# A change to a kernel

A Trainium2 kernel in Tile for eight cores. Each change is traced through the code before it is run; then its result is given, and at the end why.

## The inputs

From the reference program:

~~~python
kernel_name = 'mk_hybrid_d1_jaxref_r8_2a3c00'
~~~

The reference program's inputs, by name, type and shape, before any split over the cores:

~~~text
L0_attn_a_x: bfloat16 [8, 512, 128]
L0_attn_a_w_qkv: bfloat16 [384, 128]
L0_attn_a_w_proj: bfloat16 [128, 128]
L0_attn_a_b_proj: bfloat16 [128]
L0_attn_b_W_in: bfloat16 [772, 128]
L0_attn_b_conv_w: bfloat16 [512, 4]
L0_attn_b_conv_b: bfloat16 [512]
L0_attn_b_dt_bias: bfloat16 [4]
L0_attn_b_A_log: bfloat16 [4]
L0_attn_b_D: bfloat16 [4]
L0_attn_b_norm_w: bfloat16 [256]
L0_attn_b_W_out: bfloat16 [128, 256]
L0_ffn_scale: bfloat16 [128]
L0_ffn_gate_w: bfloat16 [16, 128]
L0_ffn_gate_b: bfloat16 [16]
L0_ffn_mlp1_w: bfloat16 [16, 256, 128]
L0_ffn_mlp1_b: bfloat16 [16, 256]
L0_ffn_mlp2_w: bfloat16 [16, 128, 128]
L0_ffn_mlp2_b: bfloat16 [16, 128]
~~~

## The kernel

This version passes the check below.

~~~python
import math
from concourse.libnrt import PhysicalAddress, get_dma_mask_from_physical, logical_to_physical_core_id
from concourse import bass, mybir
F32 = mybir.dt.float32
BF16 = mybir.dt.bfloat16
F16 = mybir.dt.float16
AF = mybir.ActivationFunctionType
OP = mybir.AluOpType
AX = mybir.AxisListType
ALPHA = 1.702
LIMIT = 7.0
EPS = 1e-5
NE = 16
SILU_CAP = ALPHA * LIMIT / (1.0 + math.exp(-ALPHA * LIMIT))
def input_shard_spec():
    return {"L0_attn_a_x": (("core_a", "core_b", "hbm"), None, None)}
def kernel(tc, ins, outs):
    nc = tc.nc
    pe, dve, act, pool, sp = nc.tensor, nc.vector, nc.scalar, nc.gpsimd, nc.sync
    out = outs[0]
    with (
        tc.tile_pool(name="sb", bufs=1) as sb,
        tc.tile_pool(name="wk", bufs=3) as wk,
        tc.tile_pool(name="ps", bufs=8, space=bass.MemoryType.PSUM) as pp,
    ):
        def S(shape, dt, name):
            return sb.tile(shape, dt, name=name, tag=name)
        def P(shape, dt=F32):
            return pp.tile(shape, dt, name="ps", tag="ps")
        x = ins["L0_attn_a_x"][0]
        x_nat = S([128, 4, 128], BF16, "x_nat")
        for a, eng in ((0, sp), (1, act)):
            eng.dma_start(out=x_nat[:, 2 * a : 2 * a + 2, :], in_=x[256 * a : 256 * a + 256].rearrange("(c s) e -> s c e", s=128))
        wqkv = S([128, 3, 128], BF16, "wqkv")
        sp.dma_start(out=wqkv[:], in_=ins["L0_attn_a_w_qkv"].rearrange("(t h) e -> h t e", t=3))
        wproj = S([128, 128], BF16, "wproj")
        act.preload_act_table_set("natural_log_exp_and_others")
        act.dma_start(out=wproj[:], in_=ins["L0_attn_a_w_proj"][:, :])
        x_pj = S([128, 4, 128], BF16, "x_pj")
        sp.dma_start(out=x_pj[:], in_=x.rearrange("(p j) e -> p j e", j=4))
        w2 = S([128, 8, 2, 128], BF16, "w2")
        for a in range(2):
            sp.dma_start(out=w2[64 * a : 64 * a + 64, :, :, :],
                         in_=ins["L0_ffn_mlp2_w"][8 * a : 8 * a + 8].rearrange("k (h b) i -> h k b i", b=2))
        def bcast_load(name, n, eng):
            t = S([128, n], BF16, "bc_" + name)
            eng.dma_start(out=t[:], in_=ins[name][:].partition_broadcast(128))
            return t
        def row_load(name, n, eng, dt=BF16):
            t = S([1, n], BF16, "row_" + name)
            eng.dma_start(out=t[:], in_=ins[name][:].unsqueeze(0))
            return t
        bproj = bcast_load("L0_attn_a_b_proj", 128, sp)
        gatew = S([NE, 128], BF16, "gatew")
        sp.dma_start(out=gatew[:], in_=ins["L0_ffn_gate_w"][:, :])
        fscale = S([128, 1], BF16, "fscale")
        sp.dma_start(out=fscale[:], in_=ins["L0_ffn_scale"][:].unsqueeze(1))
        gateb = row_load("L0_ffn_gate_b", NE, sp)
        w1 = S([128, NE, 128], BF16, "w1")
        sp.dma_start(out=w1[:], in_=ins["L0_ffn_mlp1_w"].rearrange("e (i two) h -> i e two h", two=2)[:, :, 0, :])
        b1r = S([NE, 256], BF16, "b1r")
        sp.dma_start(out=b1r[:], in_=ins["L0_ffn_mlp1_b"][:, :])
        b2 = S([NE, 128], BF16, "b2")
        sp.dma_start(out=b2[:], in_=ins["L0_ffn_mlp2_b"][:, :])
        win = S([128, 6, 128], BF16, "win")
        sp.dma_start(out=win[:], in_=ins["L0_attn_b_W_in"][0:768, :].rearrange("(t c) d -> c t d", c=128))
        windt = S([4, 128], BF16, "windt")
        sp.dma_start(out=windt[:], in_=ins["L0_attn_b_W_in"][768:772, :])
        convw = S([128, 512, 4], BF16, "convw")
        sp.dma_start(out=convw[:].rearrange("p c w -> p (c w)"),
                     in_=ins["L0_attn_b_conv_w"].rearrange("c w -> (c w)").partition_broadcast(128))
        convbr = bcast_load("L0_attn_b_conv_b", 512, sp)
        convbc = S([128, 4], BF16, "convbc")
        sp.dma_start(out=convbc[:], in_=ins["L0_attn_b_conv_b"].rearrange("(t c) -> c t", c=128))
        dtb = row_load("L0_attn_b_dt_bias", 4, sp)
        alog = bcast_load("L0_attn_b_A_log", 4, sp)
        dvec = bcast_load("L0_attn_b_D", 4, sp)
        normw = S([128, 2], BF16, "normw")
        sp.dma_start(out=normw[:], in_=ins["L0_attn_b_norm_w"].rearrange("(t c) -> c t", c=128))
        wout = S([128, 256], BF16, "wout")
        sp.dma_start(out=wout[:], in_=ins["L0_attn_b_W_out"][:, :])
        ident = S([128, 128], BF16, "ident")
        pool.memset(ident[:], 0.0)
        pool.affine_select(out=ident[:], in_=ident[:], compare_op=OP.not_equal, fill=1.0, base=0,
                           pattern=[[-1, 128]], channel_multiplier=1)
        identh = S([128, 128], F16, "identh")
        ones = S([128, 128], BF16, "ones")
        dve.memset(ones[:], 1.0)
        onesh = S([128, 128], F16, "onesh")
        pool.memset(onesh[:], 1.0)
        eps = S([128, 2], F32, "eps")
        dve.memset(eps[:, 0:1], EPS * EPS / (1.0 + EPS))
        dve.memset(eps[:, 1:2], EPS)
        zero3 = S([128, 515], F16, "uT")
        uT = zero3
        pool.memset(uT[:, 0:3], 0.0)
        upper = S([128, 128], BF16, "upper")
        pool.memset(upper[:], 1.0)
        pool.affine_select(out=upper[:], in_=upper[:], compare_op=OP.is_ge, fill=0.0, base=0,
                           pattern=[[1, 128]], channel_multiplier=-1)
        slow = S([128, 128], BF16, "slow")
        pool.memset(slow[:], 1.0)
        pool.affine_select(out=slow[:], in_=slow[:], compare_op=OP.is_gt, fill=0.0, base=0,
                           pattern=[[-1, 128]], channel_multiplier=1)
        mhalf = S([128, 4], F32, "mhalf")
        pool.memset(mhalf[:], -0.5)
        junk = S([128, 512], BF16, "junk")
        dve.memset(junk[:], 1.0)
        def warm(n, cols=512):
            w_ps = P([128, 512])
            for _ in range(n):
                pe.matmul(w_ps[:, 0:cols], junk[:, 0:128], junk[:, 0:cols], start=True, stop=True)
        def tr8(src, dt, idt):
            t_ps = P([128, 8, 128], dt)
            for e in range(8):
                pe.transpose(t_ps[:, e, :], src(e), idt[:])
            return t_ps
        def norm_head(emit, xin, nm, eps_i, next_set, half_done, filler=None, first=2, heat=None, filler0=None, between=None):
            mv = S([128, 4, 2], F32, nm + "_mv")
            st = S([128, 4, 6], F32, nm + "_st")
            r = S([128, 4], F32, nm + "_r")
            t = S([128, 4, 128], F16, nm + "_t")
            tT_ps = [P([128, 2, 128], F16) for _ in range(2)]
            ln = S([128, 4], F32, nm + "_ln")
            heat_ps = P([128, 4, 128]) if heat else None
            def bn(j):
                dve.bn_stats(st[:, j, :], xin[:, j, :])
            def rstd_half(a):
                for j in (2 * a, 2 * a + 1):
                    dve.bn_aggr(mv[:, j, :], st[:, j, :])
                act.activation(ln[:, 2 * a : 2 * a + 2], mv[:, 2 * a : 2 * a + 2, 1], AF.Ln, bias=eps[:, eps_i : eps_i + 1])
                act.activation(r[:, 2 * a : 2 * a + 2], ln[:, 2 * a : 2 * a + 2], AF.Exp, scale=-0.5)
            emit(0)
            emit(1)
            bn(0)
            emit(2)
            bn(1)
            rstd_half(0)
            if filler0 is not None:
                filler0()
            emit(3)
            bn(2)
            bn(3)
            rstd_half(1)
            if filler is not None:
                filler()
            act.preload_act_table_set(next_set)
            for j in range(4):
                dve.tensor_scalar(t[:, j, :], xin[:, j, :], mv[:, j, 0:1], r[:, j : j + 1], OP.subtract, OP.mult)
                pe.transpose(tT_ps[j // 2][:, j % 2, :], t[:, j, :], identh[:])
                if j == 1 and between is not None:
                    between()
                if heat:
                    for _ in range(heat[j]):
                        pe.matmul(heat_ps[:], junk[:, 0:128], t[:, j, :].unsqueeze(1).to_broadcast([128, 4, 128]),
                                  start=True, stop=True)
                if j == first:
                    half_done(0, tT_ps[0])
            half_done(1, tT_ps[1])
            return mv, r
        def lnexp(out_t, v, bias, scale, name):
            l = S(list(out_t.shape), F32, name + "_l")
            act.activation(l[:], v, AF.Ln, bias=bias, scale=scale)
            act.activation(out_t[:], l[:], AF.Exp, scale=-0.5)
        SETA = "natural_log_exp_and_others"
        SETS = "silu_and_others"
        order = tc.manual_schedule(engines={mybir.EngineType.PE, mybir.EngineType.Activation, mybir.EngineType.DVE})
        order.__enter__()
        warm(6)
        mv = S([128, 4, 2], F32, "a_mv")
        st = S([128, 4, 6], F32, "a_st")
        rln = S([128, 4], F32, "a_ln")
        rstd = S([128, 4], F32, "a_r")
        for a in range(2):
            hs = slice(2 * a, 2 * a + 2)
            for j in (2 * a, 2 * a + 1):
                dve.bn_stats(st[:, j, :], x_nat[:, j, :])
            for j in (2 * a, 2 * a + 1):
                dve.bn_aggr(mv[:, j, :], st[:, j, :])
            act.activation(rln[:, hs], mv[:, hs, 1], AF.Ln, bias=eps[:, 1:2])
            act.activation(rstd[:, hs], rln[:, hs], AF.Exp, scale=-0.5)
        dve.tensor_copy(identh[:], ident[:])
        m_ps = P([128, 128])
        pe.matmul(m_ps[:], wqkv[:, 0, :], wqkv[:, 1, :], start=True, stop=True)
        m_sb = S([128, 128], F16, "m_sb")
        act.mul(m_sb[:], m_ps[:], 1.0 / math.sqrt(8.0))
        h = S([128, 4, 128], F16, "h")
        hT_ps = [P([128, 256], F16) for _ in range(2)]
        wvp_ps = P([128, 2, 128], BF16)
        for j in range(4):
            dve.tensor_scalar(h[:, j, :], x_nat[:, j, :], mv[:, j, 0:1], rstd[:, j : j + 1], OP.subtract, OP.mult)
            pe.transpose(hT_ps[j // 2][:, (j % 2) * 128 : (j % 2) * 128 + 128], h[:, j, :], identh[:])
            if j < 2:
                pe.transpose(wvp_ps[:, j, :], wproj[:] if j else wqkv[:, 2, :], ident[:])
        hT = S([128, 512], F16, "hT")
        for a in range(2):
            dve.tensor_copy(hT[:, 256 * a : 256 * a + 256], hT_ps[a][:])
        warm(1)
        wvp = S([128, 2, 128], BF16, "wvp")
        act.copy(wvp[:], wvp_ps[:])
        w2T = S([128, NE, 128], BF16, "w2T")
        def w2tr(half):
            return tr8(lambda n: w2[:, 4 * half + n // 2, n % 2, :], BF16, ident)
        def w2ev(half, ps):
            o = w2T[:].rearrange("i (a k) (b h) -> i a (k b) h", a=2, b=2)[:, :, 8 * half : 8 * half + 8, :]
            act.copy(o.rearrange("i a m h -> i m a h"), ps[:].rearrange("i m (a h) -> i m a h", a=2))
        aT = S([128, 512], F16, "aT")
        for i in range(2):
            a_ps = P([128, 256])
            pe.matmul(a_ps[:], m_sb[:], hT[:, 256 * i : 256 * i + 256], start=True, stop=True)
            if i == 0:
                act.copy(aT[:, 0:256], a_ps[:])
            else:
                dve.tensor_copy(aT[:, 256:512], a_ps[:])
        w2a = w2tr(0)
        w2ev(0, w2a)
        x_rb = S([128, 4, 128], F32, "x_rb")
        pool.tensor_tensor(x_rb[:], x_pj[:], bproj[:].unsqueeze(1).to_broadcast([128, 4, 128]), OP.add)
        nmx = S([128, 4], F32, "nmx")
        ssum = S([128, 4], F32, "ssum")
        rsum = S([128, 4], F32, "rsum")
        p_sb = S([128, 4, 512], F16, "p_sb")
        wpn = S([128, 4, 128], F16, "wpn")
        s_ps = []
        for j in range(4):
            sp_ = P([128, 512])
            pe.matmul(sp_[:], aT[:, j * 128 : (j + 1) * 128], hT[:], start=True, stop=True)
            s_ps.append(sp_)
            if j == 1:
                v_ps = P([128, 4, 128])
                for j in range(4):
                    pe.matmul(v_ps[:, j, :], hT[:, j * 128 : (j + 1) * 128], wvp[:, 0, :], start=(j == 0), stop=(j == 3),
                              skip_group_check=True)
        w1T = S([128, NE, 128], BF16, "w1T")
        warm(3)
        w2b = w2tr(1)
        v = S([128, 4, 128], BF16, "v")
        for j in range(4):
            dve.reduce_max(nmx[:, j : j + 1], s_ps[j][:], axis=AX.X, negate=True)
            act.activation(p_sb[:, j, :], s_ps[j][:], AF.Exp, bias=nmx[:, j : j + 1], accum_out=ssum[:, j : j + 1])
        z_sb = S([128, 4, 4, 128], BF16, "z_sb")
        y_ps = [P([128, 2, 128]) for _ in range(2)]
        def zmm(j):
            z_ps = P([128, 4, 128])
            for kb in range(4):
                pe.matmul(z_ps[:, kb, :], p_sb[:, j, kb * 128 : (kb + 1) * 128], wpn[:, j, :], start=(kb == 0), stop=(kb == 3),
                          skip_group_check=True)
            return z_ps
        def ymm(j):
            for kb in range(4):
                pe.matmul(y_ps[j // 2][:, j % 2, :], v[:, kb, :], z_sb[:, j, kb, :], start=(j % 2 == 0 and kb == 0),
                          stop=(j % 2 == 1 and kb == 3), skip_group_check=True)
        dve.reciprocal(rsum[:, 0:2], ssum[:, 0:2])
        dve.tensor_scalar_mul(wpn[:, 0, :], wvp[:, 1, :], rsum[:, 0:1])
        dve.tensor_scalar_mul(wpn[:, 1, :], wvp[:, 1, :], rsum[:, 1:2])
        for j in (2, 3):
            dve.reciprocal(rsum[:, j : j + 1], ssum[:, j : j + 1])
            dve.tensor_scalar_mul(wpn[:, j, :], wvp[:, 1, :], rsum[:, j : j + 1])
        zp = [zmm(j) for j in range(4)]
        act.copy(z_sb[:, 0, :, :], zp[0][:])
        act.copy(v[:], v_ps[:])
        act.copy(z_sb[:, 1, :, :], zp[1][:])
        dve.tensor_copy(z_sb[:, 2, :, :], zp[2][:])
        dve.tensor_copy(z_sb[:, 3, :, :], zp[3][:])
        w1a = tr8(lambda e: w1[:, e, :], BF16, ident)
        for j in (0, 2, 1, 3):
            ymm(j)
        w1b = tr8(lambda e: w1[:, 8 + e, :], BF16, ident)
        act.copy(w1T[:, 0:8, :], w1a[:])
        w2ev(1, w2b)
        fsc = S([128, 1], F32, "fsc")
        pool.tensor_scalar(fsc[:], fscale[:], (1.0 + EPS) ** -0.5, 1.0, OP.mult, OP.mult)
        b1e = S([NE, 128], BF16, "b1e")
        pool.tensor_scalar(b1e[:], b1r[:].rearrange("e (i two) -> e i two", two=2)[:, :, 0], 1.0, 1.0, OP.mult, OP.mult)
        b2s = S([NE, 128], F16, "b2s")
        pool.tensor_scalar(b2s[:].rearrange("e (b h) -> e h b", b=2), b2[:].rearrange("e (h b) -> e h b", b=2), ALPHA / 8.0, 1.0, OP.mult, OP.mult)
        winT = S([128, 8, 128], BF16, "winT")
        gb_ps = P([128, 2, NE], BF16)
        pe.transpose(gb_ps[:, 0, :], gatew[:], ident[0:NE, 0:NE])
        pe.transpose(gb_ps[:, 1, :], b1e[:], ident[0:NE, 0:NE])
        gwT = S([128, NE], BF16, "gwT")
        b1T = S([128, NE], F32, "b1T")
        act.copy(gwT[:], gb_ps[:, 0, :])
        act.mul(b1T[:], gb_ps[:, 1, :], ALPHA)
        wxbc_ps = P([128, 4, 128], BF16)
        for i in range(4):
            pe.transpose(wxbc_ps[:, i, :], win[:, 2 + i, :], ident[:])
        wdt = S([128, 4], BF16, "wdt")
        nega = S([128, 4], F32, "nega")
        warm(1)
        act.copy(winT[:, 2:3, :], wxbc_ps[:, 0:1, :])
        x1 = S([128, 4, 128], F32, "x1")
        def emit_x1(j):
            dve.tensor_tensor(x1[:, j, :], y_ps[j // 2][:, j % 2, :], x_rb[:, j, :], OP.add)
        wz = winT[:, 0:2, :].rearrange("d a c -> d (a c)")
        wxbc = winT[:, 2:6, :].rearrange("d a c -> d (a c)")
        wc = S([128, 4, 512], F16, "wc")
        woT = S([128, 2, 128], BF16, "woT")
        convb128 = S([128, 256], F16, "convb128")
        nw = S([128, 2], F32, "nw")
        di = S([128, 4, 128], BF16, "di")
        dv = S([128, 4], F32, "dv")
        cbc = S([128, 4], F32, "cbc")
        def upper_experts(lo, hi):
            dve.tensor_copy(w1T[:, lo:hi, :], w1b[:, lo - 8 : hi - 8, :])
        def mid_weights():
            act.copy(winT[:, 3:6, :], wxbc_ps[:, 1:4, :])
        def pool_weights():
            for w in range(4):
                pool.tensor_tensor(wc[:, w, :], wxbc, convw[:, :, w], OP.mult)
            pool.tensor_scalar(convb128[:], convbr[:, 0:256], 1.0 / 128.0, 1.0, OP.mult, OP.mult)
            pool.tensor_copy(nw[:], normw[:])
            pool.tensor_copy(cbc[:], convbc[:])
            pool.tensor_copy(dv[:], dvec[:])
            for hh in range(4):
                pool.tensor_scalar(di[:, hh, :], ident[:], dv[:, hh : hh + 1], 1.0, OP.mult, OP.mult)
        def ffn(emit, xin, nm, xout, after_base, last_set, filler=None, mid=None, heat=None, pool_rows=(), pool_muls=(), first_row=6, after_muls=None, filler0=None, hot=0, upper=None):
            tT = S([128, 4, 128], F16, nm + "tT")
            s = S([128, NE, 512], F16, nm + "s")
            lg = P([128, 4, NE])
            pe.matmul(lg[:], ones[0:1, :], gateb[:].unsqueeze(1).to_broadcast([1, 4, NE]), start=True, stop=False,
                      skip_group_check=True)
            NSPLIT = 2
            if hot:
                warm(hot)
            def hid_half(e, a):
                h_ps = P([128, 256])
                pe.matmul(h_ps[:], w1T[:, e, :], tT[:, 2 * a : 2 * a + 2, :], start=True, stop=True)
                act.activation(s[:, e, 256 * a : 256 * a + 256], h_ps[:], AF.Silu, bias=b1T[:, e : e + 1], scale=ALPHA)
            def logits(a):
                for j in (2 * a, 2 * a + 1):
                    pe.matmul(lg[:, j, :], tT[:, j, :], gwT[:], start=False, stop=(j == 3), skip_group_check=True)
            def half_done(a, tT_ps):
                if a == 0:
                    dve.tensor_scalar_mul(tT[:, 0:2, :], tT_ps[:], fsc[:, 0:1])
                    for e in range(NSPLIT):
                        hid_half(e, 0)
                    logits(0)
                else:
                    dve.tensor_scalar_mul(tT[:, 2:4, :], tT_ps[:], fsc[:, 0:1])
                    logits(1)
                    hid_half(0, 1)
            mv, r1 = norm_head(emit, xin, nm, 0, SETS, half_done, None, first=3, heat=heat, filler0=filler0,
                           between=upper and (lambda: upper(8, 10)))
            b1p = S([128, 4], F32, nm + "b1p")
            nmb = S([128, 4], F32, nm + "nmb")
            base = S([128, 4, 128], F32, nm + "base")
            pool.tensor_scalar(b1p[:], r1[:], 1.0, 1.0, OP.mult, OP.add)
            pool.tensor_tensor(nmb[:], mv[:, :, 0], r1[:], OP.mult)
            pool.tensor_scalar(nmb[:], nmb[:], -1.0, 1.0, OP.mult, OP.mult)
            for j in range(4):
                pool.tensor_scalar(base[:, j, :], xin[:, j, :], b1p[:, j : j + 1], nmb[:, j : j + 1], OP.mult, OP.add)
            def hid(e):
                h_ps = P([128, 512])
                pe.matmul(h_ps[:], w1T[:, e, :], tT[:].rearrange("p j e -> p (j e)"), start=True, stop=True)
                act.activation(s[:, e, :], h_ps[:], AF.Silu, bias=b1T[:, e : e + 1], scale=ALPHA)
            def clamp(e, n):
                dve.tensor_scalar_min(s[:, e : e + n, :], s[:, e : e + n, :], SILU_CAP)
            v8 = S([128, 4, 8], F32, nm + "v8")
            for j in range(4):
                dve.max(v8[:, j, :], lg[:, j, :])
            z = S([128, 4, NE], F32, nm + "z")
            dve.tensor_tensor(z[:], lg[:], v8[:, :, 0:1].to_broadcast([128, 4, NE]), OP.subtract)
            th = S([128, 4, NE], F32, nm + "th")
            act.activation(th[:], z[:], AF.Tanh, scale=0.5)
            mask = S([128, 4, NE], F32, nm + "mask")
            dve.tensor_tensor(mask[:], lg[:], v8[:, :, 3:4].to_broadcast([128, 4, NE]), OP.is_ge)
            if upper is not None:
                upper(10, 14)
            for e in range(1, NSPLIT):
                hid_half(e, 1)
            for e in range(NSPLIT, 9):
                hid(e)
            if mid is not None:
                mid()
            den = S([128, 4, NE], F32, nm + "den")
            dve.tensor_scalar(den[:], th[:], -1.0, 1.0, OP.mult, OP.add)
            if upper is not None:
                upper(14, 16)
            dve.reciprocal(den[:], den[:])
            em = S([128, 4, NE], F16, nm + "em")
            dve.scalar_tensor_tensor(em[:], den[:], -0.5, mask[:], OP.add, OP.mult)
            sm = S([128, 4], F32, nm + "sm")
            rs = S([128, 4], F32, nm + "rs")
            acc = [P([128, 2, 128]) for _ in range(2)]
            FROM = first_row
            def route(e, n=2):
                r_ps = P([128, 2, 512], F16)
                for i in range(n):
                    for j in range(4):
                        pe.transpose(r_ps[:, i, j * 128 : (j + 1) * 128], em[:, j, e + i : e + i + 1].to_broadcast([128, 128]),
                                     identh[:])
                return r_ps[:, 0:n, :]
            sws = S([128, NE, 512], F16, "sws")
            def mul(e, n, rows):
                dve.tensor_tensor(sws[:, e : e + n, :], s[:, e : e + n, :], rows, OP.mult)
            def down(e, half):
                for k in range(2):
                    j = 2 * half + k
                    pe.matmul(acc[half][:, k, :], sws[:, e, j * 128 : (j + 1) * 128], w2T[:, e, :], start=False,
                              stop=(e == NE - 1 and k == 1), skip_group_check=True)
            def down2(e):
                for i in range(2):
                    down(e + i, 0)
                    down(e + i, 1)
            rT_ps = P([NE, 512], F16)
            for j in range(4):
                pe.transpose(rT_ps[:, j * 128 : (j + 1) * 128], em[:, j, :], identh[:])
            rT = S([NE, 512], F16, nm + "rT")
            rb = S([128, NE - FROM, 512], F16, nm + "rb")
            def rows(e, n):
                return rb[:, e - FROM : e - FROM + n, :]
            r0 = route(0)
            r2 = route(2)
            clamp(0, 2)
            dve.tensor_copy(rT[:], rT_ps[:])
            for e in range(FROM, NE):
                (pool if e in pool_rows else sp).dma_start(out=rb[:, e - FROM, :], in_=rT[e : e + 1, :].unsqueeze(1).to_broadcast([1, 128, 512]))
            after_base()
            hid(9)
            for j in range(4):
                pe.matmul(acc[j // 2][:, j % 2, :], rT[:, j * 128 : (j + 1) * 128], b2s[:], start=(j % 2 == 0), stop=False,
                          skip_group_check=True)
            clamp(2, 2)
            mul(0, 2, r0)
            dve.reduce_sum(sm[:], em[:], axis=AX.X)
            hid(10)
            r4 = route(4)
            clamp(4, 2)
            mul(2, 2, r2)
            dve.tensor_scalar_mul(sm[:], sm[:], ALPHA / 8.0)
            r6 = route(6, 1) if FROM == 7 else None
            hid(11)
            down2(0)
            clamp(6, 2)
            mul(4, 2, r4)
            dve.reciprocal(rs[:], sm[:])
            hid(12)
            hid(13)
            down2(2)
            clamp(8, 2)
            def downs(*es):
                for e in es:
                    down(e, 0)
                    down(e, 1)
            def gate(e):
                if e in pool_muls:
                    pool.tensor_tensor(sws[:, e, :], s[:, e, :], rows(e, 1)[:, 0, :], OP.mult)
                else:
                    mul(e, 1, rows(e, 1))
            if r6 is not None:
                mul(6, 1, r6)
            for e in range(FROM, 8):
                gate(e)
            hid(14)
            hid(15)
            act.preload_act_table_set(last_set)
            downs(4, 5)
            gate(8)
            downs(6)
            clamp(10, 2)
            gate(9)
            gate(10)
            downs(7, 9)
            for e in (11, 12, 13, 14):
                clamp(e + 1, 1)
                gate(e)
                if e == 11:
                    downs(8, 11)
                elif e == 12:
                    downs(12)
                else:
                    if e == 13:
                        down(10, 0)
                    down(e, 0)
            if after_muls is not None:
                after_muls()
            for half in range(2):
                cols = slice(256 * half, 256 * half + 256)
                dve.tensor_tensor(sws[:, 15, cols], s[:, 15, cols], rb[:, 15 - FROM, cols], OP.mult)
                if half == 1:
                    for e in (10, 13, 14):
                        down(e, 1)
                down(15, half)
            def emit_out(j):
                dve.scalar_tensor_tensor(
                    xout[:, j, :].rearrange("p (h b) -> p b h", b=2), acc[j // 2][:, j % 2, :].rearrange("p (b h) -> p b h", b=2),
                    rs[:, j : j + 1], base[:, j, :].rearrange("p (h b) -> p b h", b=2), OP.mult, OP.add)
            return emit_out
        x2 = S([128, 4, 128], F32, "x2")
        emit_x2 = ffn(emit_x1, x1, "f1", x2, pool_weights, SETA, heat=(1, 1, 0, 0), pool_muls=(8, 10, 12), first_row=7, filler0=mid_weights, upper=upper_experts)
        zo_ps = P([128, 4, 128], BF16)
        for i in range(4):
            pe.transpose(zo_ps[:, i, :], win[:, i, :] if i < 2 else wout[:, 128 * (i - 2) : 128 * (i - 1)], ident[:])
        wdt_ps = P([128, 4], BF16)
        pe.transpose(wdt_ps[:], windt[:], ident[0:4, 0:4])
        act.activation(nega[:], alog[:], AF.Exp)
        act.copy(wdt[:], wdt_ps[:])
        warm(4)
        uTj = uT[:, 3:515].rearrange("d (p j) -> d j p", j=4)
        def u_done(a, u_ps):
            if a == 0:
                dve.tensor_copy(uTj[:, 0:2, :], u_ps[:])
            else:
                dve.tensor_copy(uTj[:, 2:4, :], u_ps[:])
        x_pss = [P([128, 2, 256]) for _ in range(2)]
        for x_ps in x_pss:
            for k in range(2):
                pe.matmul(x_ps[:, k, :], onesh[:], convb128[:], start=(k == 0), stop=False, skip_group_check=True)
        dt_ps = P([128, 4, 4])
        pe.matmul(dt_ps[:], ones[0:1, :], dtb[:].unsqueeze(1).to_broadcast([1, 4, 4]), start=True, stop=False, skip_group_check=True)
        norm_head(emit_x2, x2, "m", 1, "softplus", u_done, first=3)
        act.copy(winT[:, 0:2, :], zo_ps[:, 0:2, :])
        act.copy(winT[:, 6:8, :], zo_ps[:, 2:4, :])
        for t in range(2):
            pool.tensor_scalar(woT[:, t, :], winT[:, 6 + t, :], nw[:, t : t + 1], 1.0, OP.mult, OP.mult)
        warm(2)
        for c in range(4):
            pe.matmul(dt_ps[:, c, :], uT[:, 3 + 128 * c : 131 + 128 * c], wdt[:], start=False, stop=(c == 3),
                      skip_group_check=True)
        dt = S([128, 4, 4], F32, "dt")
        act.activation(dt[:], dt_ps[:], AF.Softplus)
        act.preload_act_table_set(SETA)
        dtab = S([128, 16], BF16, "dtab")
        dve.tensor_tensor(dtab[:].rearrange("s (c h) -> s c h", c=4), dt[:], nega[:].unsqueeze(1).to_broadcast([128, 4, 4]), OP.mult)
        def taps(b_ps, t, ws):
            for w in ws:
                pe.matmul(b_ps[:], wc[:, w, t * 128 : (t + 1) * 128], uT[:, w : w + 512], start=(w == 0), stop=(w == 3))
        PAIRS = [(0, 1), (0, 2), (0, 3), (1, 2), (1, 3), (2, 3)]
        efac = S([128, 9, 4], F32, "efac")
        def decays():
            cum_ps = P([128, 9, 4])
            def mm(lo, hi, l, c, start, stop):
                pe.matmul(cum_ps[:, lo:hi, :], l[:], dtab[:, 4 * c : 4 * c + 4].unsqueeze(1).to_broadcast([128, hi - lo, 4]),
                          start=start, stop=stop, skip_group_check=True)
            for c in range(1, 4):
                mm(c - 1, c, upper, c, c == 1, False)
            mm(3, 6, slow, 0, False, False)
            mm(6, 8, slow, 1, False, False)
            mm(8, 9, slow, 2, False, False)
            mm(4, 6, ones, 1, False, False)
            mm(5, 6, ones, 2, False, False)
            mm(7, 8, ones, 2, False, True)
            act.activation(efac[:], cum_ps[:], AF.Exp, scale=-1.0)
        ud = S([128, 16, 128], BF16, "ud")
        def make_ud(c, eng):
            eng.tensor_tensor(
                ud[:, 4 * c : 4 * c + 4, :], upper[:].unsqueeze(1).to_broadcast([128, 4, 128]),
                dtab[:, 4 * c : 4 * c + 4].unsqueeze(2).to_broadcast([128, 4, 128]), OP.mult)
        ell = S([128, 4, 4, 128], BF16, "ell")
        def seg(c):
            sg = P([128, 4, 128])
            pe.matmul(sg[:], slow[:], ud[:, 4 * c : 4 * c + 4, :], start=True, stop=True)
            act.activation(ell[:, c, :, :], sg[:], AF.Exp, scale=-1.0)
        def xproj(c):
            x_ps = x_pss[c // 2]
            for k in range(2):
                for w in range(4):
                    t0 = 128 * (c + k) + w
                    pe.matmul(x_ps[:, k, :], uT[:, t0 : t0 + 128], wc[:, w, 0:256], start=False, stop=(k == 1 and w == 3),
                              skip_group_check=True)
            return x_ps
        def zproj(c):
            z_ps = P([128, 2, 256])
            for k in range(2):
                pe.matmul(z_ps[:, k, :], uT[:, 3 + 128 * (c + k) : 131 + 128 * (c + k)], wz, start=(k == 0),
                          stop=(k == 1), skip_group_check=True)
            return z_ps
        make_ud(3, pool)
        for c in range(3):
            make_ud(c, dve)
        b_ps = P([128, 512])
        c_ps = P([128, 512])
        taps(b_ps, 2, range(3))
        decays()
        seg(0)
        taps(b_ps, 2, range(3, 4))
        seg(1)
        seg(3)
        seg(2)
        act.preload_act_table_set(SETS)
        x0_ps = xproj(0)
        taps(c_ps, 3, range(4))
        x2_ps = xproj(2)
        for c in (0, 1, 3, 2):
            dve.tensor_tensor(ell[:, c, :, :], ell[:, c, :, :], upper[:].unsqueeze(1).to_broadcast([128, 4, 128]), OP.mult)
        wfac = S([128, 6, 4], F32, "wfac")
        pool.tensor_tensor(wfac[:, 0:3, :], efac[:, 3:6, :], dt[:, 0:1, :].to_broadcast([128, 3, 4]), OP.mult)
        pool.tensor_tensor(wfac[:, 3:5, :], efac[:, 6:8, :], dt[:, 1:2, :].to_broadcast([128, 2, 4]), OP.mult)
        pool.tensor_tensor(wfac[:, 5, :], efac[:, 8, :], dt[:, 2, :], OP.mult)
        xb = S([128, 4, 256], BF16, "xb")
        sz = S([128, 4, 256], BF16, "sz")
        bT = S([128, 512], BF16, "bT")
        cT = S([128, 512], BF16, "cT")
        act.activation(xb[:, 0:2, :], x0_ps[:], AF.Silu)
        act.activation(bT[:], b_ps[:], AF.Silu, bias=cbc[:, 2:3])
        act.activation(cT[:], c_ps[:], AF.Silu, bias=cbc[:, 3:4])
        act.activation(xb[:, 2:4, :], x2_ps[:], AF.Silu)
        z0_ps = zproj(0)
        act.activation(sz[:, 0:2, :], z0_ps[:], AF.Silu)
        z2_ps = zproj(2)
        wm = S([128, 4, 4, 128], BF16, "wm")
        dtx = S([128, 4, 4, 64], BF16, "dtx")
        xst = S([128, 6, 4, 64], BF16, "xst")
        gT = S([128, 2, 512], BF16, "gT")
        g2T = S([128, 2, 512], BF16, "g2T")
        def xh(c):
            return xb[:, c, :].rearrange("s (h p) -> s h p", h=4)
        def wide(v):
            return v.unsqueeze(2).to_broadcast([128, 4, 64])
        for i in (0, 1, 3, 2, 4, 5):
            pool.tensor_tensor(xst[:, i, :, :], xh(PAIRS[i][0]), wide(wfac[:, i, :]), OP.mult)
        def make_dtx(c):
            dve.tensor_tensor(dtx[:, c, :, :], xh(c), wide(dt[:, c, :]), OP.mult)
        make_dtx(0)
        make_dtx(1)
        y_ps = [P([128, 2, 4, 64]) for _ in range(2)]
        yi_sb = S([128, 4, 4, 64], BF16, "yi_sb")
        def skip(c, start):
            for hh in range(4):
                pe.matmul(y_ps[c // 2][:, c % 2, hh, :], di[:, hh, :], xb[:, c, hh * 64 : hh * 64 + 64],
                          start=(start and hh == 0), stop=False, skip_group_check=True)
        skip(0, True)
        skip(1, False)
        gm = S([128, 4, 128], BF16, "gm")
        goff = S([128, 6, 128], BF16, "goff")
        gt_ps = [P([128, 2, 128]) for _ in range(2)]
        for c in range(4):
            pe.matmul(gt_ps[c // 2][:, c % 2, :], bT[:, 128 * c : 128 * c + 128], cT[:, 128 * c : 128 * c + 128], start=(c % 2 == 0),
                      stop=(c % 2 == 1), skip_group_check=True)
        dve.tensor_copy(gm[:, 0:2, :], gt_ps[0][:])
        go_ps = P([128, 3, 128])
        pe.matmul(go_ps[:], bT[:, 0:128], cT[:, 128:512], start=True, stop=True)
        go2_ps = P([128, 3, 128])
        pe.matmul(go2_ps[:, 0:2, :], bT[:, 128:256], cT[:, 256:512], start=True, stop=False, skip_group_check=True)
        pe.matmul(go2_ps[:, 2, :], bT[:, 256:384], cT[:, 384:512], start=False, stop=True, skip_group_check=True)
        skip(2, True)
        skip(3, False)
        act.copy(goff[:, 0:3, :], go_ps[:])
        act.copy(goff[:, 3:6, :], go2_ps[:])
        act.activation(sz[:, 2:4, :], z2_ps[:], AF.Silu)
        act.copy(gm[:, 2:4, :], gt_ps[1][:])
        def inter_mm(c):
            yi_ps = P([128, 4, 64])
            ids = [i for i, p in enumerate(PAIRS) if p[1] == c]
            for n, i in enumerate(ids):
                pe.matmul(yi_ps[:], goff[:, i, :], xst[:, i, :, :], start=(n == 0), stop=(n == len(ids) - 1), skip_group_check=True)
            return yi_ps
        def inter_sb(c, yi_ps):
            dve.tensor_tensor(yi_sb[:, c, :, :], yi_ps[:], wide(efac[:, c - 1, :]), OP.mult)
        def inter_add(c, last=False):
            pe.matmul(y_ps[c // 2][:, c % 2, :, :], ident[:], yi_sb[:, c, :, :], start=False, stop=last, skip_group_check=True)
        def local(c, last=True):
            for hh in range(4):
                pe.matmul(y_ps[c // 2][:, c % 2, hh, :], wm[:, c, hh, :], dtx[:, c, hh, :], start=False,
                          stop=(last and c % 2 == 1 and hh == 3), skip_group_check=True)
        def mix(c):
            dve.tensor_tensor(wm[:, c, :, :], ell[:, c, :, :], gm[:, c, :].unsqueeze(1).to_broadcast([128, 4, 128]), OP.mult)
        g = S([128, 4, 256], BF16, "g")
        def gate(c):
            dve.tensor_tensor(g[:, c : c + 2, :], y_ps[c // 2][:].rearrange("s c h p -> s c (h p)"), sz[:, c : c + 2, :], OP.mult)
        def flip(i):
            ps = [P([128, 256], BF16) for _ in range(2)]
            for t in range(2):
                for k in range(2):
                    pe.transpose(ps[t][:, 128 * k : 128 * k + 128], g[:, 2 * i + k, 128 * t : 128 * t + 128], ident[:])
            return ps
        def unflip(i, ps):
            cols = slice(256 * i, 256 * i + 256)
            dve.tensor_copy(gT[:, 0, cols], ps[0][:])
            act.activation(g2T[:, 1, cols], ps[1][:], AF.Square)
            act.activation(g2T[:, 0, cols], ps[0][:], AF.Square)
            dve.tensor_copy(gT[:, 1, cols], ps[1][:])
        mix(0)
        mix(1)
        make_dtx(2)
        make_dtx(3)
        yi1 = inter_mm(1)
        local(0)
        yi2 = inter_mm(2)
        inter_sb(1, yi1)
        for hh in range(4):
            act.mul(yi_sb[:, 2, hh, :], yi2[:, hh, :], efac[:, 1, hh : hh + 1])
        act.preload_act_table_set(SETA)
        local(1, False)
        mix(2)
        inter_add(1, True)
        yi3 = inter_mm(3)
        local(2)
        mix(3)
        inter_sb(3, yi3)
        gate(0)
        inter_add(2)
        local(3, False)
        inter_add(3, True)
        gate(2)
        f0 = flip(0)
        unflip(0, f0)
        f1 = flip(1)
        unflip(1, f1)
        warm(2)
        ss_ps = P([128, 4])
        for t in (1, 0):
            for j in range(4):
                pe.matmul(ss_ps[:, j : j + 1], g2T[:, t, j : 512 : 4], ones[:, 0:1], start=(j == 0 and t == 1),
                          stop=(j == 3 and t == 0), skip_group_check=True)
        rr = S([128, 4], F32, "g_r")
        lnexp(rr, ss_ps[:], eps[:, 1:2], 1.0 / 256.0, "g")
        o_ps = [P([128, 2, 128]) for _ in range(2)]
        for j in range(4):
            for t in range(2):
                pe.matmul(o_ps[j // 2][:, j % 2, :], gT[:, t, j : 512 : 4], woT[:, t, :], start=(j % 2 == 0 and t == 0),
                          stop=(j % 2 == 1 and t == 1), skip_group_check=True)
        warm(8)
        every = S([128, 2, 8, 256], BF16, "every")
        pool.memset(every[:], 0.0)
        x3 = S([128, 4, 128], F32, "x3")
        def emit_x3(j):
            dve.scalar_tensor_tensor(x3[:, j, :], o_ps[j // 2][:, j % 2, :], rr[:, j : j + 1], x2[:, j, :], OP.mult, OP.add)
        def nothing():
            pass
        xo = S([128, 4, 128], BF16, "xo")
        emit_xo = ffn(emit_x3, x3, "f2", xo, nothing, SETS, heat=(1, 1, 0, 0), hot=2, pool_rows=(7, 9, 11, 13), pool_muls=(7, 8, 10), first_row=6)
        for j in range(4):
            emit_xo(j)
        order.__exit__(None, None, None)
        xof = xo[:].rearrange("p (a j) e -> p a (j e)", a=2)
        outv = out.rearrange("r (p a j) e -> p a r (j e)", a=2, j=2)
        pieces = [(i, slice(64 * a, 64 * a + 64)) for i in range(2) for a in range(2)]
        with tc.collective(replica_groups=[list(range(8))], shared_outs=[every[:]], sems=4) as cc:
            for arm in tc.SwitchCoreId([mybir.EngineType.Pool]):
                rank = arm.logical % 8
                root = arm.logical - rank
                phys = [logical_to_physical_core_id(root + r, arm.node_id_4, trn_type="TRN2") for r in range(8)]
                assert phys[rank] == arm.pa.phys
                masks = [get_dma_mask_from_physical(phys[r], phys[0]) for r in range(8)]
                if rank:
                    pa = PhysicalAddress.from_phys(phys[0], node_id=arm.node_id_4)
                    for k, (i, ps) in enumerate(pieces):
                        cc.remote_dma(every[ps, i, rank], xof[ps, i, :], remote_sem=cc.sems[k], pid=pa.pnc,
                                      routing_id=pa.rid, dma_engine_mask=masks[rank])
                else:
                    cc.wait_entry_barrier(synchronizes=[every[:]])
                    for k, (i, ps) in enumerate(pieces):
                        cc.wait_inc(cc.sems[k], sum(bin(m).count("1") for m in masks[1:]), acquire=[every[ps, i]])
        for i in range(2):
            sp.dma_start(out=outv[:, i, 0], in_=xof[:, i, :])
        for i, ps in pieces:
            sp.dma_start(out=outv[ps, i, 1:8], in_=every[ps, i, 1:8])
~~~

## The check

Each version is built for the chip and then run in the instruction-level simulator with its race detector on. The run must end, and the outputs must be finite and agree with the reference within bounds. A version can fail by a data race, a semaphore race, a deadlock, NaN or inf, wrong values, a read of memory that it has not written, or a refusal by the build. The simulator fills memory that was never written with NaN and refuses most reads of bytes that still belong to an earlier tile. Tile gives a tile its slot at its first write; tiles of one tag take their slots in the order in which the code first writes them, while other ready work may be reordered; a deadlock over slots is found when the kernel is built.

## Change 1, to the kernel above

~~~diff
--- before.py
+++ after.py
@@ -415,6 +415,11 @@
             clamp(0, 2)
             dve.tensor_copy(rT[:], rT_ps[:])
             for e in range(FROM, NE):
+                if nm == "f1" and e >= 8:
+                    if e % 2 == 0:
+                        sp.dma_start(out=rb[:, e - FROM : e - FROM + 2, :].rearrange("p e c -> e p c"),
+                                     in_=rT[e : e + 2, :].unsqueeze(1).to_broadcast([2, 128, 512]))
+                    continue
                 (pool if e in pool_rows else sp).dma_start(out=rb[:, e - FROM, :], in_=rT[e : e + 1, :].unsqueeze(1).to_broadcast([1, 128, 512]))
             after_base()
             hid(9)
~~~

### Trace

1. The diff has one hunk, in `ffn`, inside `for e in range(FROM, NE)`. For `nm == "f1"` and `e >= 8`, single-row DMAs on `sp` become pair DMAs. The destination is `rb[:, e - FROM : e - FROM + 2, :].rearrange("p e c -> e p c")` and the source is `rT[e : e + 2, :].unsqueeze(1).to_broadcast([2, 128, 512])`. Odd `e` from 9 hits `continue`. No tag, pool, PSUM bank or semaphore is named; `f2` is untouched.

2. Loop by hand for `f1`. `first_row=7` gives FROM = 7, and `rb` is `[128, 9, 512]` F16. e=7 takes the old line into slot 0. e=8 covers slots 1:3 from rT rows 8:10, and e=9 continues. e=10 covers 3:5, e=12 covers 5:7, and e=14 covers 7:9 from rows 14:16. Nine slots are covered once each, and `rT` has 16 rows, so neither index runs past its tensor. Coverage by name closes.

3. Is a queue assignment lost? `f1` passes no `pool_rows`, so every old DMA was already on `sp`. Nothing moves between queues.

4. Are the readers ordered behind the pair? `gate(e)` reads `rows(e, 1)` = `rb[:, e - 7 : e - 6, :]`, on DVE or, for 8, 10 and 12, on Pool; the last reads are `rb[:, 15 - FROM, cols]`. Tile adds waits from the tile accesses it traces. If the write is recorded over its nominal range, each reader waits for its pair; `gate(8)` now waits for row 9 as well, which costs only time. No cycle arises, since the pair needs only `dve.tensor_copy(rT[:], rT_ps[:])`, issued before.

5. Source operand: dim 0 of `rT[e : e + 2, :]` steps the partition with count 2, then a zero-step 128, then 512 contiguous elements. The partition remains in dim 0, and a source may repeat. Shapes agree at [2, 128, 512], and both sides are F16, so an HWDGE copy needs no cast.

6. Destination operand: one `rb` row is 9 × 512 = 4608 elements, or 9216 bytes. After the rearrangement the dims are e (step 512, count 2), p (step 4608, count 128), c (step 1, count 512). Dim 0 is therefore a step inside a partition, and the partition step sits in dim 1. Can an SBUF-side DMA pattern have that order? The Trainium skill's DMA page says the DGE takes the partition from dim 0 only and applies later steps inside that partition's row, so such a pattern mis-addresses. The exemption is a destination walked through a shape register; nothing printed makes one here.

7. Other rearrangements in the kernel do not excuse it. `x_nat`, `w2`, `win` and `w1` reorder the DRAM side, and their SBUF side keeps partitions first. The `convw` view merges free dims only. In the old row DMA, `rb[:, e - FROM, :]` leads with 128 partitions. The pair is the first DMA here whose SBUF operand has partitions second.

8. Consequences if the pattern is lowered literally: dim 1 reaches 127 × 9216 = 1,170,432 bytes along one partition, far beyond 224 KiB. Rows 8 to 15 of `rb` on the intended partitions would stay unwritten, and `gate(8)` would read them. If a builder validates the leading SBUF dim as a row step, 512 against 4608 is refused earlier. The same DMA page says the compiler rejects the plain transposed form and that others can build; which check meets this one is not in the printed lines. A simulator that indexed flatly would land every element correctly.

9. Descriptor count: 2 × 128 runs of 1024 bytes, at most 128 per engine with k = 2, plus the completion one. This is far under 65,535.

10. Weighing: coverage, dtype, source and ordering close. The destination's partition order stays open and violates the addressing rule for all four pair DMAs on every schedule. The earliest place to meet it is the build's operand check. Should the build accept it, an out-of-bounds or unwritten access follows, and flat indexing would be the route to a pass. The forecast is a refusal by the build.

Verdict before the run: the build refuses it (chance of passing: 30 in 100).

### Result

The version was refused by the build.

~~~text
ValueError: I-532: neuron-cc cannot compile the DMA traced at kernel.py:501. Its destination access pattern on f1rb_510 is [[512, 2], [4608, 128], [1, 512]] ([step, count] in elements, after Bass reshaped it to match the other side), starting at element 512. Dim 0 has a step of 512, but dim 0 on SB visits partitions, which are 4608 elements apart in this tensor. To stay inside one partition, make that partition dim 0 with a count of 1 and put the steps in later dims, for example tile[p : p + 1, :].rearrange("o (a b) -> o a b", b=...). To visit several partitions, step a multiple of 4608 elements, or issue one DMA for each step of dim 0.
~~~

## Trying a fix

Step 6 found it: in `f1rb_510`, [512, 2] leads where partitions are 4608 apart; element 512 is slot 1, the e=8 pair. Swapping the order alone moves the slip to `rT`, whose rows occupy different partitions. Both rows of a pair must share one source partition; a second shifted transpose supplies that.

~~~diff
--- before.py
+++ after.py
@@ -404,8 +404,10 @@
                     down(e + i, 0)
                     down(e + i, 1)
-            rT_ps = P([NE, 512], F16)
+            rT_ps = P([NE, 1024], F16)
             for j in range(4):
                 pe.transpose(rT_ps[:, j * 128 : (j + 1) * 128], em[:, j, :], identh[:])
-            rT = S([NE, 512], F16, nm + "rT")
+                if nm == "f1":
+                    pe.transpose(rT_ps[0 : NE - 1, 512 + j * 128 : 512 + (j + 1) * 128], em[:, j, 1:NE], identh[:])
+            rT = S([NE, 1024], F16, nm + "rT")
             rb = S([128, NE - FROM, 512], F16, nm + "rb")
             def rows(e, n):
@@ -414,12 +416,14 @@
             r2 = route(2)
             clamp(0, 2)
-            dve.tensor_copy(rT[:], rT_ps[:])
+            dve.tensor_copy(rT[:, 0:512], rT_ps[:, 0:512])
+            if nm == "f1":
+                dve.tensor_copy(rT[0 : NE - 1, 512:1024], rT_ps[0 : NE - 1, 512:1024])
             for e in range(FROM, NE):
                 if nm == "f1" and e >= 8:
                     if e % 2 == 0:
-                        sp.dma_start(out=rb[:, e - FROM : e - FROM + 2, :].rearrange("p e c -> e p c"),
-                                     in_=rT[e : e + 2, :].unsqueeze(1).to_broadcast([2, 128, 512]))
+                        sp.dma_start(out=rb[:, e - FROM : e - FROM + 2, :].rearrange("p e c -> p (e c)"),
+                                     in_=rT[e : e + 1, :].unsqueeze(1).to_broadcast([1, 128, 1024]))
                     continue
-                (pool if e in pool_rows else sp).dma_start(out=rb[:, e - FROM, :], in_=rT[e : e + 1, :].unsqueeze(1).to_broadcast([1, 128, 512]))
+                (pool if e in pool_rows else sp).dma_start(out=rb[:, e - FROM, :], in_=rT[e : e + 1, 0:512].unsqueeze(1).to_broadcast([1, 128, 512]))
             after_base()
             hid(9)
~~~

Partition e of `rT` now holds row e in columns 0:512 and row e + 1 in 512:1024, so each pair is a one-partition broadcast like the accepted single-row DMA. The PSUM tile takes 2048 bytes, exactly one bank, so the slot sequence is unchanged. SBUF grows by 1024 bytes per partition for each `rT`. Partition 15 of the second half is never written, but no pair reads it. The remaining risk is a rule on the 15-column transpose. Chance of passing: 88 in 100.

The patched version passed the check.

The run confirms that four one-partition pair broadcasts build and give right values; the patched version was not run on a chip. For the check it cures the fault and keeps all four pair DMAs. It gives up some economy: `f1` gains four transposes, a DVE copy that every pair waits for, and 1024 bytes per partition, which `f2` also reserves without using. The printed code shows no other such operand.

## Why change 1 failed

The rule that decides the case is that dim 0 of an SBUF operand visits partitions. For a DMA, as the message puts it, its step must be whole partition rows, or its count must be 1 with the steps in later dims. The message states this, and the Trainium skill's DMA page gives the ground for it. That page describes such a pattern as building and mis-addressing, and names the plain transposed form as the one rejected; the run shows that the build refuses this one too. Before the change, `out=rb[:, e - FROM, :]` kept the 128 partitions in dim 0.

On a chip. The build refuses this version, so no program exists and nothing reaches a chip.

The trace in hindsight. The forecast was right. Step 6 decided it, and it holds. Step 8 left three routes open: literal lowering, a refusal, or flat indexing. The result settles the refusal, by the comparison step 8 named, "512 against 4608". The choice in step 10 was partly a guess, since step 8 admitted that which check meets the pattern is "not in the printed lines". The patched version bears out step 10's weighing: coverage and ordering were sound, and the pairs pass once both operands keep a legal dim 0.

To carry over. When a change merges several DMAs into one by rearranging an SBUF operand, source or destination, write out its [step, count] list. Check that dim 0 steps whole partition rows, or has a count of 1, and that the later dims are meant to stay inside a partition.
